# A change to a kernel

A Trainium2 kernel in raw Bass. Each change is traced through the code before it is run; then its result is given, and at the end why.

## The inputs

From the reference program:

~~~python
kernel_name = 'mk_adaln_attn_ffn_d1_seqx_r8_7fd052'
~~~

The reference program's inputs, by name, type and shape:

~~~text
x: float32 [8, 128, 256]
itok_B_0_6: int32 [8]
itok_Bx257_0_4111: int32 [8, 257]
itok_B_37_3939: int32 [8]
L0_cond_W: float32 [256, 256]
L0_cond_A: float32 [8, 16, 256]
L0_cond_Bm: float32 [8, 256, 16]
L0_cond_scalings: float32 [8]
L0_attn_W_in: float32 [8224, 256]
L0_attn_W_out: float32 [256, 2048]
L0_attn_gamma: float32 [2048]
L0_attn_beta: float32 [2048]
L0_attn_D: float32 [32, 64]
L0_cond2_Wq: float32 [256, 256]
L0_cond2_Wk: float32 [128, 256]
L0_cond2_Wv: float32 [128, 256]
L0_cond2_Wo: float32 [256, 256]
L0_cond2_q_norm_scale: float32 [32]
L0_cond2_k_norm_scale: float32 [32]
L0_cond2_k_blocks: float32 [4112, 4, 16, 32]
L0_cond2_v_blocks: float32 [4112, 4, 16, 32]
L0_ffn_w1: float32 [1024, 256]
L0_ffn_w2: float32 [256, 1024]
~~~

## The kernel

This version passes the check below. Parts that the changes do not touch are left out, as marked.

~~~python
from contextlib import ExitStack
import concourse.bass as bass
from concourse import mybir
F32 = mybir.dt.float32
F32R = mybir.dt.float32r
BF16 = mybir.dt.bfloat16
F16 = mybir.dt.float16
I32 = mybir.dt.int32
ALU = mybir.AluOpType
ACT = mybir.ActivationFunctionType
AX = mybir.AxisListType
P = 128
B, T, DM = 8, 128, 256
TOK = B * T
HALF = TOK // 2
KD = DM // P
H, HP = 32, 64
DI = H * HP
NG = 8
GH = H // NG
GW = GH * HP
FT = DI // P
WC = DM + 4
NP = B // 2
PT = 2 * T
RANK_ALL = 128
AH, AG, HD = 8, 4, 32
QK = (AH + AG) * HD
QL = 4
QW = AH * HD
KV = 2 * AG * HD
NBLK, BLK = 257, 16
CACHE_ROWS = 16 * NBLK * BLK
WIN = 128
NKEY = 2 * WIN
FF = 1024
FFT = FF // P
LN_EPS, RMS_EPS, Q_EPS = 1e-5, 1e-6, 1e-5
MAGIC = 12582912.0
HALF_MAGIC = 1536.0
WORD_MAGIC = MAGIC + 0x6600
NEG = -1.0e30
SM_SCALE = 1.0 / 16.0
TWO_PI = 6.283185307179586
TURN = (6.28125, 0.0019350051879882812, 3.019916050561733e-07)
PI_SAFE = 3.1415925
SKIP = 4096.0
SLOTS, LEAD = 17, 8
WROTE = SLOTS - LEAD
TROW = NBLK + LEAD
C_ID, C_EYE, C_JM, C_INV, C_P, C_AD, C_TAB, C_SLOT = 0, 128, 1152, 1408, 1424, 1425, 1426, 1434
C_ORD, C_N = 1434 + SLOTS, 1434 + SLOTS + B
class Count:
    def __init__(self):
        self.base, self.turn, self.per, self.k = 0, None, 0, 0
    def next(self):
        self.k += 1
        return self.now()
    def now(self):
        return self.base + self.k if self.turn is None else self.turn * self.per + (self.base + self.k)
    def enter(self, turn, per):
        self.base, self.turn, self.per, self.k = self.base + self.k, turn, per, 0
    def leave(self, turns):
        assert self.k == self.per, (self.k, self.per)
        self.base, self.turn, self.k = self.base + self.per * turns, None, 0
def build(nc, d, out):
    ctx = ExitStack()
    with ctx:
        def sb(name, shape, dt=F32, where=ctx):
            return where.enter_context(nc.sbuf_tensor(name, shape, dt))
        def sem(name):
            return ctx.enter_context(nc.semaphore(name))
        def sems(names):
            return [sem("s_" + name) for name in names.split()]
        dec_d = nc.dram_tensor("dec_scratch", [H, B, T], F32).ap()
        new_d = nc.dram_tensor("newkv_scratch", [TOK, KV], F32).ap()
# ... lines 77 to 91 left out
        ones = sb("ones", [P, P])
        magic = sb("magic", [P, 3])
        bw = sb("bw", [P, DM])
        sqs = sb("sqs", [P, NP, 2 * PT])
# ... lines 96 to 152 left out
        s_kt, s_kte, s_klo, s_sc, s_max, s_nb, s_exp = sems("kt kte klo sc max nb exp")
        s_pt, s_pte, s_pv, s_o = sems("pt pte pv o")
        s_ao, s_aoe, s_xq, s_xt, s_xte = sems("ao aoe xq xt xte")
        s_h, s_gelu, s_gq, s_gt, s_gte, s_f, s_fin = sems("h gelu gq gt gte f fin")
        s_out = [sem("s_out0"), sem("s_out1")]
        bank = ctx.enter_context(nc.psum_tensor("bank", [P, 8, 512], F32))
# ... lines 159 to 161 left out
        def sb1(name, shape, dt=F32):
            return sb(name, shape, dt, phase1)
# ... lines 164 to 245 left out
        wrms = sb("wrms", [P, 2])
        ident16 = sb("ident16", [P, P], F16)
        xqT = y_flat[:, 13312:13568].bitcast(BF16).rearrange("p (s k n) -> p s k n", s=2, k=KD)
        gq = (fbuf[:, 0:1024], y_flat[:, 10240:11264])
        gqT = fbuf[:, 1024:2048].bitcast(BF16).rearrange("p (s n) -> p s n", s=2)
        o_out = y_flat[:, 13568:14080].rearrange("p (s n) -> p s n", s=2)
        ao_sb = y_flat[:, 14080:14592].rearrange("p (s n) -> p s n", s=2)
        hid = y_flat[:, 8192:10240].rearrange("p (s n) -> p s n", s=2)
        def low_half(words, c):
            return words.bitcast(F16).rearrange("p (n u) -> p n u", u=2)[:, c * P:(c + 1) * P, 0]
        w1 = kv_new[:].rearrange("p b n -> p (b n)")
        w2 = w2_in[:]
        wr = nwt[:]
        def qkv_bank(n):
            return bank[:, 3 if n == B - 1 else 7, :]
        def first_head(n):
            return 0 if n < QL else AH
        def products_before(n):
            return 4 * min(n, QL) + 2 * max(n - QL, 0)
        block = ctx.enter_context(nc.Block())
        def mixer_over(eng):
            eng.wait_ge(s_y, NG * NP + 2)
            eng.wait_ge(s_gate, NG * NP + 2)
            eng.wait_ge(s_sz, NG * NP + 1)
            eng.wait_ge(s_x, NG * NP + 1)
            eng.wait_ge(s_wxz, NG)
        @block.sync
        def _(sp):
# ... lines 274 to 318 left out
            for n in range(B):
                sp.wait_ge(s_fin, n + 1)
                sp.dma_start(out[n], o_out[:, n % 2, :]).then_inc(s_out[n % 2], 16)
            for n in range(2):
                sp.wait_ge(s_out[n], 16 * B // 2)
        @block.gpsimd
        def _(pool):
# ... lines 326 to 329 left out
            for raw, hi, lo, landed, done in ((wbc, wbc_hi, wbc_lo, s_wbc_in, s_wbc), (wxz, wxz_hi, wxz_lo, s_wxz_in, s_wxz)):
                pool.wait_ge(landed, 16)
                nc.gpsimd.tensor_tensor(hi[:], raw[:], zero[:].unsqueeze(2).broadcast_to([P, KD, 512]), ALU.add).then_inc(s_hi, 1)
                pool.wait_ge(s_hi, 1 if raw is wbc else 2)
                nc.gpsimd.tensor_tensor(lo[:], raw[:], hi[:].bitcast(F32), ALU.subtract).then_inc(done, 1)
            step = Count()
            def slots_read():
                pool.wait_ge(s_taddr, 1)
                for b in range(B):
                    nc.gpsimd.indirect_dma_start(wtab[:, b, :], None, d["tables"],
                                                 bass.IndirectOffsetOnAxis(ap=taddr[:, b:b + 1], axis=0),
                                                 bounds_check=B * TROW - 1, oob_is_err=False).then_inc(s_wtab, 16)
            def cache_rows():
# ... lines 343 to 346 left out
                nc.gpsimd.tensor_tensor(key[:], slotf[:], kvsf[:].unsqueeze(1).broadcast_to([P, 2, B]),
                                        ALU.subtract).then_inc(s_slot, 1)
                pool.wait_ge(s_slot, step.next())
                nc.gpsimd.tensor_tensor(chosen, key[:].unsqueeze(3).broadcast_to([P, 2, B, SLOTS]),
                                        slot_no.unsqueeze(1).unsqueeze(1).broadcast_to([P, 2, B, SLOTS]),
                                        ALU.subtract).then_inc(s_slot, 1)
                pool.wait_ge(s_slot, step.next())
                nc.gpsimd.tensor_scalar(chosen, chosen, 0.0, None, ALU.is_equal).then_inc(s_slot, 1)
# ... lines 355 to 372 left out
            def written_spans():
# ... lines 374 to 384 left out
                pool.wait_ge(s_slot, step.next())
                nc.gpsimd.tensor_tensor(key_or[:], key_or[:], key_lo[:], ALU.subtract).then_inc(s_slot, 1)
                pool.wait_ge(s_slot, step.next())
                nc.gpsimd.tensor_tensor(key_or[:], key_or[:], kv15[:].unsqueeze(2).broadcast_to([P, B, WROTE]),
                                        ALU.subtract).then_inc(s_slot, 1)
                pool.wait_ge(s_slot, step.next())
                nc.gpsimd.tensor_tensor(key_or[:], key_or[:], first_order.unsqueeze(2).broadcast_to([P, B, WROTE]),
# ... lines 392 to 397 left out
            def mixed(pairs):
                pool.wait_ge(s_y, pairs + 2)
            def winners(hf):
                def spans(x):
                    return x[:].rearrange("p b n -> p (b n)").unsqueeze(1).broadcast_to([P, B, B * WROTE])
# ... lines 403 to 405 left out
                mixed(4 + 4 * hf)
                nc.gpsimd.tensor_tensor(inside, at, spans(key_lo), ALU.subtract).then_inc(s_slot, 1)
                pool.wait_ge(s_slot, step.next())
                nc.gpsimd.tensor_scalar(inside, inside, 0.0, None, ALU.is_ge).then_inc(s_slot, 1)
                step.next()
                mixed(5 + 4 * hf)
                nc.gpsimd.tensor_tensor(below, at, spans(key_hi), ALU.subtract).then_inc(s_slot, 1)
                pool.wait_ge(s_slot, step.next())
                nc.gpsimd.tensor_scalar(below, below, 0.0, None, ALU.is_lt).then_inc(s_slot, 1)
# ... lines 415 to 438 left out
            def shifted(half):
                pool.wait_ge(s_wb, 1)
                pool.wait_ge(s_xin[half], 16)
                of = x1[:, half * NP:(half + 1) * NP, :]
                nc.gpsimd.tensor_tensor(of, of, rows[:, 1, :].unsqueeze(1).broadcast_to([P, NP, DM]), ALU.add).then_inc(s_xb, 1)
            def cached(b):
                nc.gpsimd.indirect_dma_start(kv_old[:, b, :], None, d["cache"],
                                             bass.IndirectOffsetOnAxis(ap=keyi[:, 0, b:b + 1], axis=0),
                                             bounds_check=CACHE_ROWS - 1, oob_is_err=False).then_inc(s_old, 16)
# ... lines 448 to 469 left out
            def query_products(m):
                pool.wait_ge(s_qqn, m - QL + 1)
                pool.wait_ge(s_qr, 2 * m - 2)
                for t, dst in enumerate((tsin, tcos)):
                    nc.gpsimd.tensor_tensor(
                        dst[:, m % 2, 0:QW].rearrange("p (h e) -> p h e", e=HD),
                        qn[:, m % 2, 0:QW].rearrange("p (h e) -> p h e", e=HD),
                        rot[:, t, m, 0, :, :].rearrange("p u i -> p (u i)").unsqueeze(1).broadcast_to([P, AH, HD]),
                        ALU.mult).then_inc(s_qrot, 1)
            def written(b):
                for hf, dst in enumerate((kv_old, kv_new)):
                    nc.gpsimd.indirect_dma_start(dst[:, b, :], None, new_d,
                                                 bass.IndirectOffsetOnAxis(ap=wini[:, hf, b:b + 1], axis=0),
                                                 bounds_check=TOK - 1, oob_is_err=False).then_inc(s_kv[b], 16)
# ... lines 484 to 495 left out
        def _(act):
# ... lines 497 to 508 left out
            def evict(g, n, u):
                m, half = u % 4, u // 4
                act.wait_ge(s_proj, g * 16 + (n * 16 + u + 17))
                nc.scalar.copy(bcT[:, m, half * HALF:(half + 1) * HALF], bank[:, u % 2, :]).then_inc(s_bc, 1)
            def high_bc(g):
                act.wait_ge(s_wbc_in, g * 16 + 32)
                act.wait_ge(s_proj, g * 16 + 24)
                nc.scalar.copy(wbc_hi[:], wbc[:]).then_inc(s_wbh, 1)
            def high_xz(g):
                act.wait_ge(s_wxz_in, g * 16 + 32)
                act.wait_ge(s_proj, g * 16 + 32)
                nc.scalar.copy(wxz_hi[:], wxz[:]).then_inc(s_wxh, 1)
            def skip(g, p):
                if p == 0:
                    act.wait_ge(s_dnow, g + 1)
                act.wait_ge(s_dx, g * NP + p + 1)
                act.wait_ge(s_y_free, g * NP + p + 1)
                for i in range(2):
                    of = nc.scalar.activation(xd[:, p % 2, i * PT:(i + 1) * PT], bank[:, 7, i * PT:(i + 1) * PT], ACT.Identity,
                                              scale=dnow[:, i:i + 1])
                of.then_inc(s_xd, 1)
            def squared(g, p):
                act.wait_ge(s_gate, g * NP + p + 3)
                act.wait_ge(s_sqs, g * NP + p + 3)
                nc.scalar.activation(ysq[:, p % 2, :].rearrange("p (i n) -> p i n", i=2),
                                     y_T[:, bass.ds(g * 2, 2), p * PT:(p + 1) * PT], ACT.Square).then_inc(s_ysq, 1)
# ... lines 535 to 573 left out
            def deviation(n):
                act.wait_ge(s_var, n + 1)
                nc.scalar.activation(std[:, n:n + 1], nvar[:, n:n + 1], ACT.Sqrt, scale=-1.0).then_inc(s_std, 1)
            def squares(n):
                s = n % 2
                act.wait_ge(s_qkv, n + 1)
                if n >= 2:
                    act.wait_ge(s_msq, n - 1)
                    act.wait_ge(s_newd[s], 16 * (n // 2))
                h0 = first_head(n)
                nc.scalar.activation(sq[:, s, h0 * HD:QK], qkv_bank(n)[:, h0 * HD:QK], ACT.Square).then_inc(s_sq, 1)
                nc.scalar.copy(kvrow[:, s, P:2 * P], qkv_bank(n)[:, QK:512]).then_inc(s_v, 1)
                act.wait_ge(s_msq, n + 1)
                nc.scalar.activation(rms[:, s, h0:AH + AG], msq[:, s, h0:AH + AG], ACT.Sqrt).then_inc(s_rms, 1)
            def query_squares(m):
                s = m % 2
                act.wait_ge(s_q, m - QL + 1)
                if m >= QL + 2:
                    act.wait_ge(s_qmsq, m - QL - 1)
                nc.scalar.activation(sq[:, s, 0:QW], bank[:, m, 0:QW], ACT.Square).then_inc(s_qsq, 1)
                act.wait_ge(s_qmsq, m - QL + 1)
                nc.scalar.activation(rms[:, s, 0:AH], msq[:, s, 0:AH], ACT.Sqrt).then_inc(s_qrms, 1)
            def weights_squared(a):
                w, w_in = ((w1, s_w1in), (w2, s_w2in))[a]
                act.wait_ge(w_in, 16)
                if a:
                    act.wait_ge(s_wss, 1)
                nc.scalar.activation(wr[:, a, :], w, ACT.Square, accum_out=wss[:, a:a + 1]).then_inc(s_wss, 1)
            act.wait_ge(s_ang, 1)
            nc.scalar.activation(trig[:].rearrange("p a b i -> p (a b i)"), rc.rearrange("p a b i -> p (a b i)"),
                                 ACT.Sin).then_inc(s_sin, 1)
            for n in range(B):
                deviation(n)
                if n:
                    squares(n - 1)
                act.wait_ge(s_x1t, n + 1)
                nc.scalar.copy(x1T[:, n, :, :].rearrange("p k n -> p (k n)"), bank[:, 6, 0:DM]).then_inc(s_x1e, 1)
                if n == B - 1:
                    for m in range(2):
                        act.wait_ge(s_qt, m + 1)
                        nc.scalar.copy(kq_hi[:, m, 2 * P:4 * P], bank[:, 1 + m, 0:2 * P]).then_inc(s_qte, 1)
                if n in (1, 2):
                    weights_squared(n - 1)
                if n == 3:
                    act.wait_ge(s_wms, 1)
                    nc.scalar.activation(wsq[:], wms[:], ACT.Sqrt).then_inc(s_wsqrt, 1)
                if n in (4, 5):
                    w = (w1, w2)[n - 4]
                    act.wait_ge(s_wr, 1)
                    act.wait_ge(s_ones, 3)
                    nc.scalar.activation(wr[:, n - 4, :], w, ACT.Identity, bias=magic[:, 0:1],
                                         scale=wrms[:, n - 4:n - 3]).then_inc(s_wq, 1)
                if n in (5, 6):
                    act.wait_ge(s_wclip, n - 4)
                    if n == 6:
                        act.wait_ge(s_ss, NP)
                    nc.scalar.activation((w1q, w2q)[n - 5][:].rearrange("p k n -> p (k n)"), wr[:, n - 5, :], ACT.Identity,
                                         bias=magic[:, 1:2]).then_inc(s_wq, 1)
            squares(B - 1)
            for m in range(QL, B - 1):
                query_squares(m)
            def exps(n):
                s = n % 2
                act.wait_ge(s_nb, n + 2 if n else 1)
                for h in range(AH):
                    if n == 0 and h == AH // 2:
                        act.wait_ge(s_nb, 2)
                    sl = slice(h * NKEY, (h + 1) * NKEY)
                    nc.scalar.activation(nwt[:, s, sl], nwt[:, s, sl], ACT.Exp, bias=nb[:, s, h:h + 1],
                                         scale=SM_SCALE).then_inc(s_exp, 1)
            def keys_out(n):
                act.wait_ge(s_kt, n + 1)
                if n >= 2:
                    act.wait_ge(s_sc, 4 * n - 4)
                w = 2 * P if n < 2 else 4 * P
                nc.scalar.copy(kq_hi[:, n % 2, 0:w], bank[:, 0, 0:w]).then_inc(s_kte, 1)
            def probabilities_out(n, q0, q1):
                for q in range(q0, q1):
                    act.wait_ge(s_pt, 4 * n + q + 1)
                    if n >= 2:
                        act.wait_ge(s_pv, n - 1)
                    nc.scalar.copy(tr[:, n % 2, q * 512:(q + 1) * 512], bank[:, 5 + q % 2, :]).then_inc(s_pte, 1)
            keys_out(0)
            query_squares(B - 1)
            keys_out(1)
            exps(0)
            for n in range(B + 3):
                s = n % 2
                if n < B:
                    probabilities_out(n, 0, 2)
                if 0 <= n - 2 < B:
                    act.wait_ge(s_xt, n - 1)
                    if n >= 4:
                        act.wait_ge(s_h, n - 3)
                    nc.scalar.activation(xqT[:, s, :, :].rearrange("p k n -> p (k n)"), bank[:, 7, 0:P].bitcast(F16), ACT.Identity,
                                         bias=magic[:, 2:3]).then_inc(s_xte, 1)
                if n + 2 < B:
                    keys_out(n + 2)
                if 0 <= n - 1 < B:
                    act.wait_ge(s_ao, n)
                    if n >= 3:
                        act.wait_ge(s_xq, n - 2)
                    nc.scalar.copy(ao_sb[:, 1 - s, :], bank[:, 7, 0:DM]).then_inc(s_aoe, 1)
                if n < B:
                    probabilities_out(n, 2, 4)
                if 0 <= n - 2 < B:
                    if n >= 4:
                        act.wait_ge(s_gq, n - 3)
                    act.wait_ge(s_h, n - 1)
                    nc.scalar.activation(hid[:, s, :], bank[:, 3:5, :].rearrange("p a n -> p (a n)"),
                                         ACT.Gelu, scale=back[:, 0, n - 2:n - 1]).then_inc(s_gelu, 1)
                if n + 1 < B:
                    exps(n + 1)
        @block.vector
        def _(dve):
            step = Count()
            dve.wait_ge(s_front2, 32)
            nc.vector.tensor_copy(adf[:], adi[:]).then_inc(s_dve, 1)
            step.next()
            nc.vector.memset(ones[:], 1.0).then_inc(s_ones, 1)
            nc.vector.memset(magic[:, 0:1], MAGIC).then_inc(s_ones, 1)
            nc.vector.memset(magic[:, 1:2], -MAGIC).then_inc(s_ones, 1)
            nc.vector.memset(magic[:, 2:3], -HALF_MAGIC).then_inc(s_ones, 1)
            dve.wait_ge(s_con, 16)
            dve.wait_ge(s_dve, step.now())
            nc.vector.tensor_scalar(amask[:], adf[:], adapter_of, scal[:, 0:1], ALU.is_equal,
                                    ALU.mult).then_inc(s_dve, 1)
            dve.wait_ge(s_dve, step.next())
            dve.sem_inc(s_x, 1)
            dve.sem_inc(s_sz, 1)
            dve.sem_inc(s_xd, 1)
            dve.sem_inc(s_g, 4)
            dve.sem_inc(s_y_free, 2)
            dve.sem_inc(s_gate, 2)
            def adapted(half):
                dve.wait_ge(s_xa, half + 1)
                nc.vector.tensor_tensor(
                    xam[:, half * HALF:(half + 1) * HALF].rearrange("r (b t) -> r b t", t=T),
                    bank[:, half, :].rearrange("r (b t) -> r b t", t=T),
                    amask[:, half * 4:half * 4 + 4].unsqueeze(2).broadcast_to([P, 4, T]), ALU.mult).then_inc(s_xam, 1)
            def low_part(u):
                m, half = u % 2, u // 2
                sl = slice(half * HALF, (half + 1) * HALF)
                dve.wait_ge(s_h0hi, u + 1)
                nc.vector.tensor_tensor(h0lo[:, m, sl], bank[:, 2 + u, :], h0hi[:, m, sl].bitcast(F32),
                                        ALU.subtract).then_inc(s_h0lo, 1)
            def beta_rows(c0, c1):
                for c in range(c0, c1):
                    if c == 0:
                        dve.wait_ge(s_mid, 32)
                        nc.vector.tensor_scalar(bw[:], woutT[:, 0, 0:DM], gam[:, 1, 0:1], None,
                                                ALU.mult).then_inc(s_bw, 1)
                    else:
                        dve.wait_ge(s_bw, c)
                        nc.vector.scalar_tensor_tensor(bw[:], woutT[:, c, 0:DM], gam[:, 1, c:c + 1], bw[:], ALU.mult,
                                                       ALU.add).then_inc(s_bw, 1)
            adapted(0)
            dve.wait_ge(s_wain, 16)
            nc.vector.tensor_copy(wa_hi[:], wa).then_inc(s_dve, 1)
            dve.wait_ge(s_dve, step.next())
            nc.vector.tensor_tensor(wa_lo[:], wa, wa_hi[:].bitcast(F32), ALU.subtract).then_inc(s_wa, 1)
            adapted(1)
            low_part(0)
            low_part(1)
            beta_rows(0, 5)
            low_part(2)
            low_part(3)
            dve.wait_ge(s_late, 16)
            nc.vector.tensor_scalar(kvs[:], kvl[:], 4, None, ALU.logical_shift_right).then_inc(s_dve, 1)
            step.next()
            nc.vector.tensor_copy(kvf[:], kvl[:]).then_inc(s_dve, 1)
            dve.wait_ge(s_dve, step.next())
            nc.vector.tensor_copy(kvsf[:], kvs[:]).then_inc(s_dve, 1)
            dve.wait_ge(s_dve, step.next())
            nc.vector.tensor_tensor(taddr[:], kvsf[:], table_of, ALU.add).then_inc(s_taddr, 1)
            nc.vector.tensor_scalar(pos[:, 0, :], kvf[:], pcol, -float(WIN), ALU.add, ALU.add).then_inc(s_dve, 1)
            step.next()
            nc.vector.tensor_scalar(pos[:, 1, :], kvf[:], pcol, None, ALU.add).then_inc(s_dve, 1)
            step.next()
            nc.vector.tensor_scalar(thr[:], kvf[:], -1.0, float(WIN), ALU.mult, ALU.add).then_inc(s_dve, 1)
            dve.wait_ge(s_dve, step.next())
            nc.vector.tensor_scalar(thr[:], thr[:], 0.0, None, ALU.max).then_inc(s_dve, 1)
            step.next()
            nc.vector.tensor_scalar(posc[:], pos[:], 0.0, None, ALU.max).then_inc(s_dve, 1)
            dve.wait_ge(s_dve, step.next())
            nc.vector.tensor_copy(posi[:], posc[:]).then_inc(s_dve, 1)
            dve.wait_ge(s_dve, step.next())
            nc.vector.tensor_scalar(slot[:], posi[:], 4, None, ALU.logical_shift_right).then_inc(s_dve, 1)
            step.next()
            nc.vector.tensor_scalar(offi[:], posi[:], BLK - 1, None, ALU.bitwise_and).then_inc(s_dve, 1)
            dve.wait_ge(s_dve, step.next())
            nc.vector.tensor_copy(slotf[:], slot[:]).then_inc(s_dve, 1)
            step.next()
            nc.vector.tensor_copy(offf[:], offi[:]).then_inc(s_taddr, 1)
            dve.wait_ge(s_dec, 4)
            nc.vector.memset(decT[:, :, 0:1], 0.0).then_inc(s_dec0, 1)
            beta_rows(5, FT)
            def scans(g, n, p0, p1):
                for p in range(p0, p1):
                    dve.wait_ge(s_dec_in[p], g * 16 + (n * 16 + 16))
                    of = dec[:, p, :, :].rearrange("p h n -> p (h n)")
                    nc.vector.tensor_tensor_scan(of, of, eye, 0.0, ALU.mult, ALU.add).then_inc(s_scan, 1)
            def skip_scale(g, n):
                dve.wait_ge(s_xd, g * NP + (n * NP + 1))
                nc.vector.tensor_copy(dnow[:], dcol[:, bass.ds(g * 2 + 2 * n, 2)]).then_inc(s_dnow, 1)
            def low_bc(g):
                dve.wait_ge(s_wbh, g + 1)
                nc.vector.tensor_tensor(wbc_lo[:], wbc[:], wbc_hi[:].bitcast(F32), ALU.subtract).then_inc(s_wbc, 1)
            def low_xz(g):
                dve.wait_ge(s_wxh, g + 1)
                nc.vector.tensor_tensor(wxz_lo[:], wxz[:], wxz_hi[:].bitcast(F32), ALU.subtract).then_inc(s_wxz, 1)
            def group(g, more, beside=lambda p: None):
                def products(p):
                    s = p % 2
                    dve.wait_ge(s_y, g * NP + p + 1)
                    dve.wait_ge(s_scan, g * NP + p + 1)
                    dve.wait_ge(s_cb, g * NP + p + 1)
                    for k in range(2):
                        nc.vector.tensor_tensor(
                            gT[:, s, k, :, :].rearrange("s (i e) t -> s e i t", e=2),
                            bank[:, 2 + 2 * s:4 + 2 * s, k * PT:(k + 1) * PT].rearrange("s e (i t) -> s e i t", t=T),
                            dec[:, p, :, k * T:(k + 1) * T].rearrange("s (i e) t -> s e i t", e=2),
                            ALU.mult).then_inc(s_g, 1)
                def finish(p):
                    s = p % 2
                    dve.wait_ge(s_xd, g * NP + p + 2)
                    dve.wait_ge(s_y, g * NP + p + 3)
                    dve.wait_ge(s_gate, g * NP + p + 2)
                    nc.vector.tensor_tensor(ysum[:], bank[:, 6, :], xd[:, s, :], ALU.add).then_inc(s_y_free, 1)
                    dve.wait_ge(s_sz, g * NP + p + 2)
                    dve.wait_ge(s_y_free, g * NP + p + 3)
                    nc.vector.tensor_tensor(y_T[:, bass.ds(g * 2, 2), p * PT:(p + 1) * PT],
                                            ysum[:].rearrange("p (i n) -> p i n", i=2),
                                            sz[:, s, :].rearrange("p (i n) -> p i n", i=2), ALU.mult).then_inc(s_gate, 1)
                def squares_added(p):
                    dve.wait_ge(s_ysq, g * NP + p + 1)
                    dve.wait_ge(s_sqs, g * NP + p + 1)
                    nc.vector.tensor_tensor(sqs[:, p, :], sqs[:, p, :], ysq[:, p % 2, :], ALU.add).then_inc(s_sqs, 1)
# ... lines 812 to 834 left out
            def rows_written(p):
                if p == 1:
                    dve.wait_ge(s_write, 2)
                    for hf in range(2):
                        nc.vector.tensor_reduce(win[:, hf, :], written_by[hf], AX.X, ALU.max).then_inc(s_dve, 1)
                        step.next()
                    dve.wait_ge(s_dve, step.now())
                    nc.vector.tensor_scalar(wz[:], win[:], 0.0, SKIP, ALU.is_equal, ALU.mult).then_inc(s_dve, 1)
                    dve.wait_ge(s_dve, step.next())
                    nc.vector.scalar_tensor_tensor(wini[:], win[:], -1.0, wz[:], ALU.add, ALU.add).then_inc(s_win, 1)
# ... lines 845 to 854 left out
            def normed(n):
# ... lines 856 to 862 left out
                nc.vector.scalar_tensor_tensor(nvar[:, col], mu[:, col], mu[:, col], msn[:, col], ALU.mult,
                                               ALU.subtract).then_inc(s_var, 1)
                dve.wait_ge(s_std, n + 1)
                nc.vector.reciprocal(rstd[:, col], std[:, col]).then_inc(s_dve, 1)
# ... lines 867 to 873 left out
            def angles():
# ... lines 875 to 883 left out
                dve.wait_ge(s_dve, step.next())
                nc.vector.tensor_scalar(kk, ks, MAGIC, None, ALU.subtract).then_inc(s_dve, 1)
                dve.wait_ge(s_dve, step.next())
                for a in range(2):
# ... lines 888 to 949 left out
            def rotate_keys(n):
                s = n % 2
                if n >= 2:
                    dve.wait_ge(s_newd[s], 16 * (n // 2))
                sin3 = tsin[:, s, :].rearrange("p (h u i) -> p h u i", u=2, i=16)
                cos3 = tcos[:, s, :].rearrange("p (h u i) -> p h u i", u=2, i=16)
                k3 = kvrow[:, s, 0:P].rearrange("p (h u i) -> p h u i", u=2, i=16)
                for u, op in ((0, ALU.subtract), (1, ALU.add)):
                    nc.vector.tensor_tensor(k3[:, :, u, :], cos3[:, AH:, u, :], sin3[:, AH:, 1 - u, :], op).then_inc(s_qk, 1)
            def rotate_queries(n):
                s = n % 2
                if n >= QL:
                    dve.wait_ge(s_qrot, 2 * (n - QL) + 2)
                sin3 = tsin[:, s, :].rearrange("p (h u i) -> p h u i", u=2, i=16)
                cos3 = tcos[:, s, :].rearrange("p (h u i) -> p h u i", u=2, i=16)
                q3 = q_all[:, n, :].rearrange("p (h u i) -> p h u i", u=2, i=16)
                for u, op in ((0, ALU.subtract), (1, ALU.add)):
                    nc.vector.tensor_tensor(q3[:, :, u, :], cos3[:, 0:AH, u, :], sin3[:, 0:AH, 1 - u, :], op).then_inc(s_qr, 1)
            angles()
# ... lines 969 to 1009 left out
            dve.wait_ge(s_dve, step.now())
            rotate_keys(B - 1)
            query_norm(QL)
            query_norm(QL + 1)
            for m in range(2):
                dve.wait_ge(s_qte, m + 1)
                nc.vector.tensor_tensor(kq_lo[:, m, 2 * P:4 * P], bank[:, 1 + m, 0:2 * P],
                                        kq_hi[:, m, 2 * P:4 * P].bitcast(F32), ALU.subtract).then_inc(s_qlo, 1)
            nc.vector.tensor_copy(ident16[:], ident).then_inc(s_qall, 1)
            def masked(n):
                s = n % 2
                if n >= 2:
                    dve.wait_ge(s_max, 8 * n - 8)
                nc.vector.tensor_scalar(maskb[:, s, :], jm, thr[:, n:n + 1], NEG, ALU.is_lt,
                                        ALU.mult).then_inc(s_dve, 1)
                dve.wait_ge(s_dve, step.next())
                if n >= 2:
                    dve.wait_ge(s_pt, 4 * n - 4)
                    dve.wait_ge(s_nb, n)
                for h in range(AH):
                    dve.wait_ge(s_sc, 4 * n + h // 2 + 1)
                    nc.vector.tensor_tensor_reduce(
                        out=nwt[:, s, h * NKEY:(h + 1) * NKEY], in0=bank[:, 1 + h // 2, (h % 2) * NKEY:(h % 2 + 1) * NKEY],
                        in1=maskb[:, s, :], scale=1.0, scalar=NEG, op0=ALU.add, op1=ALU.max,
                        accum_out=mx[:, s, h:h + 1]).then_inc(s_max, 1)
                    if n == 0 and h == AH // 2 - 1:
                        dve.wait_ge(s_max, AH // 2)
                        nc.vector.tensor_scalar(nb[:, 0, 0:AH // 2], mx[:, 0, 0:AH // 2], -SM_SCALE, None, ALU.mult).then_inc(s_nb, 1)
                dve.wait_ge(s_max, 8 * n + 8)
                if n >= 2:
                    dve.wait_ge(s_exp, 8 * n - 8)
                h0 = 0 if n else AH // 2
                nc.vector.tensor_scalar(nb[:, s, h0:AH], mx[:, s, h0:AH], -SM_SCALE, None, ALU.mult).then_inc(s_nb, 1)
            def low_keys(n):
                w = 2 * P if n < 2 else 4 * P
                dve.wait_ge(s_kte, n + 1)
                if n >= 2:
                    dve.wait_ge(s_sc, 4 * n - 4)
                nc.vector.tensor_tensor(kq_lo[:, n % 2, 0:w], bank[:, 0, 0:w], kq_hi[:, n % 2, 0:w].bitcast(F32),
                                        ALU.subtract).then_inc(s_klo, 1)
            def quantised(src, dst, which, n, done):
                nc.vector.tensor_reduce(amax[:, which, n:n + 1], src, AX.X, ALU.max, apply_absolute_value=True).then_inc(s_dve, 1)
                dve.wait_ge(s_dve, step.next())
                nc.vector.tensor_scalar(amax[:, which, n:n + 1], amax[:, which, n:n + 1], Q_EPS, 1.0 / 127.0, ALU.max,
                                        ALU.mult).then_inc(s_dve, 1)
                dve.wait_ge(s_dve, step.next())
                nc.vector.reciprocal(qscale[:, which, n:n + 1], amax[:, which, n:n + 1]).then_inc(s_dve, 1)
                step.next()
                nc.vector.tensor_tensor(back[:, which, n:n + 1], amax[:, which, n:n + 1], irms[:, which:which + 1],
                                        ALU.mult).then_inc(s_dve, 1)
                dve.wait_ge(s_dve, step.next())
                nc.vector.tensor_scalar(dst, src, qscale[:, which, n:n + 1], WORD_MAGIC, ALU.mult, ALU.add).then_inc(done, 1)
            dve.wait_ge(s_wq, 4)
            rotate_queries(QL)
            query_norm(QL + 2)
            low_keys(0)
            query_norm(QL + 3)
            masked(0)
            low_keys(1)
            for m in range(QL + 1, B):
                rotate_queries(m)
            for n in range(B + 4):
                s = n % 2
                if 0 <= n - 1 < B:
                    m, t = n - 1, 1 - s
                    dve.wait_ge(s_pv, m + 1)
                    if m:
                        dve.wait_ge(s_o, m)
                    nc.vector.reciprocal(rsum, bank[:, 7, 2 * T:4 * T]).then_inc(s_dve, 1)
                    dve.wait_ge(s_dve, step.next())
                    if m >= 2:
                        dve.wait_ge(s_ao, m - 1)
                    nc.vector.tensor_tensor(oT[:, t, :, :].rearrange("p e n -> p (e n)"), bank[:, 7, 0:2 * T], rsum,
                                            ALU.mult).then_inc(s_o, 1)
                if 0 <= n - 4 < B:
                    m = n - 4
                    dve.wait_ge(s_f, m + 1)
                    if m >= 2:
                        dve.wait_ge(s_out[s], 16 * (m // 2))
                    nc.vector.scalar_tensor_tensor(o_out[:, s, :], bank[:, 0, 0:DM], back[:, 1, m:m + 1], x1[:, m, :],
                                                   ALU.mult, ALU.add).then_inc(s_fin, 1)
                if n + 1 < B:
                    masked(n + 1)
                if n + 2 < B:
                    low_keys(n + 2)
                if 0 <= n - 1 < B:
                    dve.wait_ge(s_aoe, n)
                    if n >= 5:
                        dve.wait_ge(s_xt, n - 4)
                    quantised(ao_sb[:, 1 - s, :], xq[(n - 1) % 4], 0, n - 1, s_xq)
                if 0 <= n - 3 < B:
                    m, t = n - 3, 1 - s
                    dve.wait_ge(s_gt, m + 1)
                    if m >= 2:
                        dve.wait_ge(s_f, m - 1)
                    nc.vector.tensor_scalar(gqT[:, t, :], bank[:, 6, :].bitcast(F16), HALF_MAGIC, None, ALU.subtract).then_inc(s_gte, 1)
                if 0 <= n - 2 < B:
                    dve.wait_ge(s_gelu, n - 1)
                    if n >= 4:
                        dve.wait_ge(s_gt, n - 3)
                    quantised(hid[:, s, :], gq[s], 1, n - 2, s_gq)
        @block.tensor
        def _(pe):
            pe.sem_inc(s_proj, 16)
            pe.sem_inc(s_y, 2)
            for half in range(2):
                hs = slice(half * HALF, (half + 1) * HALF)
                pe.wait_ge(s_xT1, 16) if half else pe.wait_ge(s_front, 16)
                for k in range(KD):
                    if half == 0:
                        pe.wait_ge(s_xT0[k], 16)
                    last = nc.tensor.matmul(bank[:, half, :], aT[:, k, :], xT[:, k, hs],
                                            start=k == 0, stop=k == KD - 1)
                last.then_inc(s_xa, 1)
                pe.wait_ge(s_wc, 16)
                for m in range(2):
                    for k in range(KD):
                        nc.tensor.matmul(bank[:, 2 + 2 * half + m, :], wcT[:, k, m * P:(m + 1) * P], xT[:, k, hs],
                                         start=k == 0, stop=False)
                pe.wait_ge(s_bT, 16)
                pe.wait_ge(s_xam, half + 1)
                for m in range(2):
                    nc.tensor.matmul(bank[:, 2 + 2 * half + m, :], bT[:, m * P:(m + 1) * P], xam[:, hs],
                                     start=False, stop=True).then_inc(s_h0, 1)
            pe.wait_ge(s_wa, 1)
            for half in range(2):
                sl = slice(half * HALF, (half + 1) * HALF)
                pe.wait_ge(s_h0lo, half * 2 + 2)
                for k in range(KD):
                    nc.tensor.matmul(bank[:, 6 + half, :], wa_hi[:, k, :], h0hi[:, k, sl], start=k == 0, stop=False)
                    nc.tensor.matmul(bank[:, 6 + half, :], wa_hi[:, k, :], h0lo[:, k, sl], start=False, stop=False)
                    last = nc.tensor.matmul(bank[:, 6 + half, :], wa_lo[:, k, :], h0hi[:, k, sl],
                                            start=False, stop=k == KD - 1)
                last.then_inc(s_alog, 1)
            def states(g, n, u):
                m, half = u % 4, u // 4
                ms, sl = slice(m * P, (m + 1) * P), slice(half * HALF, (half + 1) * HALF)
                if u == 0:
                    pe.wait_ge(s_wbc, g + (n + 1))
                if u < 2:
                    pe.wait_ge((s_x, s_sz)[u], g * NP + (n * NP + 1))
                else:
                    pe.wait_ge(s_bc, g * 8 + (n * 8 + u - 1))
                for k in range(KD):
                    nc.tensor.matmul(bank[:, u % 2, :], wbc_hi[:, k, ms], h0hi[:, k, sl],
                                     start=k == 0, stop=False)
                    nc.tensor.matmul(bank[:, u % 2, :], wbc_hi[:, k, ms], h0lo[:, k, sl], start=False, stop=False)
                    last = nc.tensor.matmul(bank[:, u % 2, :], wbc_lo[:, k, ms], h0hi[:, k, sl],
                                            start=False, stop=k == KD - 1)
                last.then_inc(s_proj, 1)
            def group(g, more):
                def products(p):
                    s = p % 2
                    if p % 2 == 0:
                        pe.wait_ge(s_bc, g * 8 + 2 * p + 4)
                    pe.wait_ge(s_g, g * B + 2 * p + 2)
                    for b in range(2):
                        ts = slice((2 * p + b) * T, (2 * p + b + 1) * T)
                        for i in range(2):
                            for e in range(2):
                                rows = slice(e * HP, (e + 1) * HP)
                                last = nc.tensor.matmul(bank[:, 2 + 2 * s + e, b * PT + i * T:b * PT + (i + 1) * T],
                                                        bcT[rows, i, ts], bcT[rows, 2 + i, ts], start=True, stop=True)
                    last.then_inc(s_cb, 1)
                def gates(p):
                    if p == 0:
                        pe.wait_ge(s_wxz, g + 1)
                        pe.wait_ge(s_bc, g * 8 + 8)
                    else:
                        pe.wait_ge(s_sz, g * NP + p + 1)
                    pair = slice(p * PT, (p + 1) * PT)
                    for i in range(2):
                        to, zs = bank[:, 1, i * PT:(i + 1) * PT], slice(GW + i * P, GW + (i + 1) * P)
                        for k in range(KD):
                            nc.tensor.matmul(to, wxz_hi[:, k, zs], h0hi[:, k, pair], start=k == 0, stop=False)
                            nc.tensor.matmul(to, wxz_hi[:, k, zs], h0lo[:, k, pair], start=False, stop=False)
                            last = nc.tensor.matmul(to, wxz_lo[:, k, zs], h0hi[:, k, pair], start=False, stop=k == KD - 1)
                    last.then_inc(s_proj, 1)
                def inputs(p):
                    if p:
                        pe.wait_ge(s_x, g * NP + p + 1)
                    for b in range(2):
                        to, ts = bank[:, 0, b * GW:(b + 1) * GW], slice((2 * p + b) * T, (2 * p + b + 1) * T)
                        for k in range(KD):
                            nc.tensor.matmul(to, h0hi[:, k, ts], wxz_hi[:, k, 0:GW], start=k == 0, stop=False)
                            nc.tensor.matmul(to, h0hi[:, k, ts], wxz_lo[:, k, 0:GW], start=False, stop=False)
                            last = nc.tensor.matmul(to, h0lo[:, k, ts], wxz_hi[:, k, 0:GW], start=False, stop=k == KD - 1)
                    last.then_inc(s_proj, 1)
# ... lines 1198 to 1233 left out
            def project(n, c0, c1):
                if c0 == 0:
                    if n >= 2:
                        pe.wait_ge(s_x1, n - 1)
                    pe.wait_ge(s_gate, (NG - 1) * NP + 2)
                for c in range(c0, c1):
                    if c == FT - 2:
                        pe.wait_ge(s_gate, (NG - 1) * NP + n // 2 + 3)
                    last = nc.tensor.matmul(bank[:, 4 + n % 2, 0:DM + 1], y_T[:, c, n * T:(n + 1) * T], woutT[:, c, 0:DM + 1],
                                            start=c == 0, stop=c == FT - 1)
                if c1 == FT:
                    last.then_inc(s_wout, 1)
            def square_sum(n):
                pe.wait_ge(s_sqs, NG * NP + n // 2 + 1)
                for i in range(2):
                    at = i * PT + n % 2 * T
                    last = nc.tensor.matmul(bank[:, n % 2 * 3, 0:1], sqs[:, n // 2, at:at + T], ones[:, 0:1], start=i == 0, stop=i == 1)
                last.then_inc(s_ss, 1)
            def turned(n):
                pe.wait_ge(s_x1, n + 1)
                if n:
                    pe.wait_ge(s_x1e, n)
                for k in range(KD):
                    last = nc.tensor.transpose(bank[:, 6, k * P:(k + 1) * P], x1[:, n, k * P:(k + 1) * P], ident)
                last.then_inc(s_x1t, 1)
            def queries(n):
                for c in range(2):
                    last = nc.tensor.transpose(bank[:, 1 + n, c * P:(c + 1) * P], q_all[:, n, c * P:(c + 1) * P], ident)
                last.then_inc(s_qt, 1)
            def qkv(n):
                pe.wait_ge(s_x1e, n + 1)
                if 0 < n < B - 1:
                    pe.wait_ge(s_qn, n)
                cols = slice(first_head(n) * HD, 512)
                for k in range(KD):
                    last = nc.tensor.matmul(qkv_bank(n)[:, cols], x1T[:, n, k, :], wqkv[:, k, cols],
                                            start=k == 0, stop=k == KD - 1)
                last.then_inc(s_qkv, 1)
            def query_rows(m):
                if m == QL + 1:
                    pe.wait_ge(s_x1, B)
                if m == QL + 2:
                    pe.wait_ge(s_x1e, B)
                if m == QL + 3:
                    pe.wait_ge(s_qn, B - 1)
                for k in range(KD):
                    last = nc.tensor.matmul(bank[:, m, 0:QW], x1T[:, m, k, :], wqkv[:, k, 0:QW], start=k == 0, stop=k == KD - 1)
                last.then_inc(s_q, 1)
# ... lines 1282 to 1308 left out
            def keys(n):
                pe.wait_ge(s_kv[n], 32)
                if n:
                    pe.wait_ge(s_klo, n)
                if n >= 6:
                    pe.wait_ge(s_fin, n - 5)
                if n >= 2:
                    pe.wait_ge(s_qr, 2 * n + 2)
                both = (kv_old[:, n, 0:P], kv_new[:, n, 0:P], q_all[:, n, 0:P], q_all[:, n, P:2 * P])
                for c, src in enumerate(both[0:2] if n < 2 else both):
                    last = nc.tensor.transpose(bank[:, 0, c * P:(c + 1) * P], src, ident)
                last.then_inc(s_kt, 1)
            def scores(n):
                s = n % 2
                pe.wait_ge(s_klo, n + 1)
                if n == 0:
                    pe.wait_ge(s_qlo, 2)
                for e in range(2):
                    for part, (q, k) in enumerate(((kq_hi, kq_hi), (kq_hi, kq_lo), (kq_lo, kq_hi))):
                        for g in range(AG):
                            if n and e == 0 and part == 0:
                                pe.wait_ge(s_max, 8 * n - 8 + 2 * g + 2)
                                if n >= 4 and g == 2:
                                    pe.wait_ge(s_gelu, n - 3)
                            rows = slice(g * HD, (g + 1) * HD)
                            last = nc.tensor.matmul(bank[:, 1 + g, e * NKEY:(e + 1) * NKEY],
                                                    q[rows, s, (2 + e) * P:(3 + e) * P], k[rows, s, 0:NKEY],
                                                    start=part == 0, stop=part == 2)
                            if e == 1 and part == 2:
                                last.then_inc(s_sc, 1)
            pe.wait_ge(s_qn, B)
            pe.wait_ge(s_qqn, 1)
            pe.wait_ge(s_qall, 1)
            keys(0)
            scores(0)
            keys(1)
            pe.wait_ge(s_wo_in, 16)
            pe.wait_ge(s_wq, 4)
            def ffn_input(m):
                pe.wait_ge(s_xq, m + 1)
                pe.wait_ge(s_o, min(m + 2, B))
                for k in range(KD):
                    last = nc.tensor.transpose(bank[:, 7, k * 64:(k + 1) * 64].bitcast(F16), low_half(xq[m % 4], k), ident16[:])
                last.then_inc(s_xt, 1)
            def probabilities(n, q0, q1):
                for q in range(q0, q1):
                    pe.wait_ge(s_exp, 8 * n + 2 * q + 2)
                    if n == 0 and q < 2:
                        pe.wait_ge(s_x1, B)
                        pe.wait_ge(s_x1e, B)
                        pe.wait_ge(s_qqn, q + 2)
                    else:
                        pe.wait_ge(s_pte, 4 * n + q - 1)
                        if q == 1 and n >= 4:
                            pe.wait_ge(s_gte, n - 3)
                    for c in range(4 * q, 4 * q + 4):
                        last = nc.tensor.transpose(bank[:, 5 + q % 2, (c % 4) * P:(c % 4 + 1) * P],
                                                   nwt[:, n % 2, c * P:(c + 1) * P], ident)
                    last.then_inc(s_pt, 1)
            def attention_out(m):
                pe.wait_ge(s_o, m + 1)
                if m:
                    pe.wait_ge(s_xte, m)
                for e in range(2):
                    last = nc.tensor.matmul(bank[:, 7, 0:DM], oT[:, m % 2, e, :], woT[:, e, :], start=e == 0, stop=e == 1)
                last.then_inc(s_ao, 1)
            def hidden(m):
                pe.wait_ge(s_xte, m + 1)
                pe.wait_ge(s_max, 8 * min(m + 4, B))
                for c in range(2):
                    for k in range(KD):
                        last = nc.tensor.matmul(bank[:, 3 + c, :], xqT[:, m % 2, k, :], w1q[:, k, c * 512:(c + 1) * 512],
                                                start=k == 0, stop=k == KD - 1)
                last.then_inc(s_h, 1)
            def rounded(m):
                pe.wait_ge(s_gq, m + 1)
                pe.wait_ge(s_pte, 4 * min(m + 4, B))
                for c in range(FFT):
                    last = nc.tensor.transpose(bank[:, 6, c * 64:(c + 1) * 64].bitcast(F16),
                                               low_half(gq[m % 2], c), ident16[:])
                last.then_inc(s_gt, 1)
            def weighted(n):
                pe.wait_ge(s_pte, 4 * n + 4)
                if n:
                    pe.wait_ge(s_aoe, n)
                else:
                    pe.wait_ge(s_qqn, B - QL)
                for to in range(2):
                    for hf, v in enumerate((kv_old, kv_new)):
                        for g in range(AG):
                            rows = slice(g * HD, (g + 1) * HD)
                            of = v[:, n, P + g * HD:P + (g + 1) * HD] if to == 0 else ones[:, 0:HD]
                            last = nc.tensor.matmul(
                                bank[rows, 7, to * 2 * T:(to + 1) * 2 * T].rearrange("p (e t) -> p e t", e=2), of,
                                tr[:, n % 2, g * 512:(g + 1) * 512].rearrange("p (e f t) -> p f e t", e=2, f=2)[:, hf],
                                start=hf == 0, stop=hf == 1)
                last.then_inc(s_pv, 1)
            def ffn_output(m):
                pe.wait_ge(s_gte, m + 1)
                pe.wait_ge(s_klo, min(m + 6, B))
                for c in range(FFT):
                    last = nc.tensor.matmul(bank[:, 0, 0:DM], gqT[:, m % 2, c * P:(c + 1) * P], w2q[:, c, :],
                                            start=c == 0, stop=c == FFT - 1)
                last.then_inc(s_f, 1)
            for n in range(B + 3):
                if n + 1 < B:
                    scores(n + 1)
                if n < B:
                    probabilities(n, 0, 2)
                if 0 <= n - 2 < B:
                    ffn_input(n - 2)
                if n + 2 < B:
                    keys(n + 2)
                if 0 <= n - 1 < B:
                    attention_out(n - 1)
                if n < B:
                    probabilities(n, 2, 4)
                if 0 <= n - 2 < B:
                    hidden(n - 2)
                if 0 <= n - 3 < B:
                    rounded(n - 3)
                if n < B:
                    weighted(n)
                if 0 <= n - 3 < B:
                    ffn_output(n - 3)
def _layout(i):
    import numpy as np
    c = np.ascontiguousarray
    f = np.float32
    x = i["x"]
    con = np.zeros((P, C_N), f)
    p = np.arange(P)[:, None]
    con[:, C_ID:C_ID + P] = np.eye(P)
    con[:, C_EYE:C_EYE + 1024] = np.tile(np.eye(P), 8)
    j = np.arange(NKEY)[None, :]
    con[:, C_JM:C_JM + NKEY] = np.where((j > p) & (j <= p + WIN), j, -1)
    con[:, C_INV:C_INV + 16] = f(1.0) / np.power(f(10000.0), np.arange(16, dtype=f) / f(16))
    con[:, C_P:C_P + 1] = p
    con[:, C_AD:C_AD + 1] = p // 16
    con[:, C_TAB:C_TAB + B] = np.arange(B) * TROW
    con[:, C_SLOT:C_SLOT + SLOTS] = np.arange(SLOTS) - LEAD
    con[:, C_ORD:C_ORD + B] = np.arange(B) * T + 1
    padded = np.pad(i["itok_Bx257_0_4111"], ((0, 0), (LEAD, SLOTS)))
    def kt(w):
        return c(w.T.reshape(w.shape[1] // P, P, w.shape[0]).transpose(1, 0, 2))
    w_in = i["L0_attn_W_in"]
    parts = [w_in[q * DI:(q + 1) * DI].reshape(NG, GW, DM) for q in range(4)]
    return {
        "con": con,
        "x": c(x),
        "xT": kt(x.reshape(TOK, DM)),
        "wcT": kt(i["L0_cond_W"]),
        "aT": kt(i["L0_cond_A"].reshape(RANK_ALL, DM)),
        "bT": c(i["L0_cond_Bm"].transpose(0, 2, 1).reshape(RANK_ALL, DM)),
        "adapter": c(i["itok_B_0_6"]),
        "scal": c(np.repeat(i["L0_cond_scalings"], 16)[:, None]),
        "wa": kt(np.tile(w_in[4 * DI:], (4, 1))),
        "wxz": c(np.stack([kt(np.concatenate([parts[0][g], parts[1][g]])) for g in range(NG)])),
        "wbc": c(np.stack([kt(np.concatenate([parts[2][g], parts[3][g]])) for g in range(NG)])),
        "dcol": c(i["L0_attn_D"].reshape(FT, P).T),
        "woutT": c(np.concatenate([kt(i["L0_attn_W_out"]), np.ones((P, FT, 1), f), np.zeros((P, FT, WC - DM - 1), f)], 2)),
        "gam": c(np.stack([i["L0_attn_gamma"].reshape(FT, P).T, i["L0_attn_beta"].reshape(FT, P).T], 1)),
        "kv_len": c(i["itok_B_37_3939"]),
        "tables": c(np.stack([padded[:, j:j + TROW] for j in range(SLOTS)], 2).reshape(B * TROW, SLOTS)),
        "cache": c(np.concatenate([i[f"L0_cond2_{n}_blocks"].transpose(0, 2, 1, 3).reshape(CACHE_ROWS, AG * HD)
                                   for n in "kv"], 1)),
        "wqkv": kt(np.concatenate([i["L0_cond2_Wq"].reshape(AG, 2, HD, DM).transpose(1, 0, 2, 3).reshape(DM, DM),
                                   i["L0_cond2_Wk"], i["L0_cond2_Wv"]])),
        "woT": c(i["L0_cond2_Wo"].T.reshape(AG, 2, HD, DM).transpose(0, 2, 1, 3).reshape(P, 2, DM)),
        "nrow": c(np.concatenate([i["L0_cond2_q_norm_scale"], i["L0_cond2_k_norm_scale"]])),
        "w1": kt(i["L0_ffn_w1"]).reshape(P, KD * FF),
        "w2": kt(i["L0_ffn_w2"]).reshape(P, FFT * DM),
    }
def kernel(**inputs):
    import numpy as np
    import concourse.bacc as bacc
    from concourse.bass_utils import run_bass_kernel_spmd as run
    arrays = _layout({k: np.asarray(v) for k, v in inputs.items()})
    nc = bacc.Bacc("TRN2", target_bir_lowering=False, num_devices=1)
    d = {n: nc.dram_tensor(f"in_{n}", a.shape, mybir.dt.from_np(a.dtype), kind="ExternalInput").ap() for n, a in arrays.items()}
    out = nc.dram_tensor("out_x", (B, T, DM), F32, kind="ExternalOutput").ap()
    build(nc, d, out)
    r = run(nc, [{f"in_{n}": a for n, a in arrays.items()}], core_ids=[0])
    return r.results[0]["out_x"]
~~~

## The check

Each version is built for the chip and then run in the instruction-level simulator with its race detector on. The run must end, and the outputs must be finite and agree with the reference within bounds. A version can fail by a data race, a semaphore race, a deadlock, NaN or inf, wrong values, a read of memory that it has not written, or a refusal by the build. The simulator fills memory that was never written with NaN and refuses most reads of bytes that still belong to an earlier tile.

## Change 1, to the kernel above

~~~diff
--- before.py
+++ after.py
@@ -682,6 +682,13 @@
                     act.wait_ge(s_h, n - 1)
                     nc.scalar.activation(hid[:, s, :], bank[:, 3:5, :].rearrange("p a n -> p (a n)"),
                                          ACT.Gelu, scale=back[:, 0, n - 2:n - 1]).then_inc(s_gelu, 1)
+                if 0 <= n - 3 < B:
+                    m = n - 3
+                    act.wait_ge(s_gt, m + 1)
+                    if m >= 2:
+                        act.wait_ge(s_f, m - 1)
+                    nc.scalar.activation(gqT[:, 1 - s, :], bank[:, 6, :].bitcast(F16), ACT.Identity,
+                                         bias=magic[:, 2:3]).then_inc(s_gte, 1)
                 if n + 1 < B:
                     exps(n + 1)
         @block.vector
@@ -1097,12 +1104,6 @@
                     if n >= 5:
                         dve.wait_ge(s_xt, n - 4)
                     quantised(ao_sb[:, 1 - s, :], xq[(n - 1) % 4], 0, n - 1, s_xq)
-                if 0 <= n - 3 < B:
-                    m, t = n - 3, 1 - s
-                    dve.wait_ge(s_gt, m + 1)
-                    if m >= 2:
-                        dve.wait_ge(s_f, m - 1)
-                    nc.vector.tensor_scalar(gqT[:, t, :], bank[:, 6, :].bitcast(F16), HALF_MAGIC, None, ALU.subtract).then_inc(s_gte, 1)
                 if 0 <= n - 2 < B:
                     dve.wait_ge(s_gelu, n - 1)
                     if n >= 4:
~~~

### Trace

1. Hunks, in order.
   - ACT loop: after the Gelu and before `exps(n + 1)`, a block for m = n - 3 waits on `s_gt` and `s_f`, reads `bank[:, 6, :]` as F16, writes `gqT[:, 1 - s, :]` with bias `magic[:, 2:3]`, and increments `s_gte`.
   - DVE loop: the `tensor_scalar` doing that conversion goes, with its waits `s_gt >= m + 1` and `s_f >= m - 1`.

2. Operand legality. `bank[:, 6, :]` is 512 fp32, so 1024 F16 per partition. `gqT` is 1024 words viewed as BF16 and split in two, so each slot holds 1024. ScalarE may read PSUM in any dtype at an element-aligned address, as the Trainium skill's PSUM page states, and the write goes to SBUF. Shapes match.

3. Are the values the same? `WORD_MAGIC` puts 0x6600 + q in the low half of each word, which as F16 is 1536 + q. The old op subtracted 1536. The new one computes 1 * in + bias with `nc.vector.memset(magic[:, 2:3], -HALF_MAGIC)`. Both are exact in fp32, and |q| <= 127 is exact in bf16. Identity adds no approximation that matters at these integers: `xqT` already takes the same form.

4. Is `magic[:, 2:3]` written before ACT reads it? The memset is near the head of the DVE stream. ACT's first new read is at n = 3, after `act.wait_ge(s_gt, 1)`. That follows PE's `pe.wait_ge(s_gq, 1)`, which follows DVE work far past the memset, with many `s_dve` waits between. Ordered.

5. Slot and trip count. At n = 3, m = 0 and 1 - s = 0; at n = 6, m = 3 and the slot is 1; at n = 10, m = 7 and the slot is 1. `ffn_output` reads `gqT[:, m % 2, ...]`, the same slot. ACT's `range(B + 3)` reaches n = 10, so all eight conversions occur and `s_gte` ends at 8.

6. Can the `gqT` write overtake a reader? For m = 2 the slot was read by `ffn_output(0)`. The moved wait `s_f >= 1` covers it; for m = 7, `s_f >= 6` covers `ffn_output(5)`. Closed by `act.wait_ge(s_f, m - 1)`.

7. First use of `fbuf[:, 1024:2048]` by ACT. Earlier users of those bytes lie partly in left-out lines. Before, DVE's own order plus PE's history protected the write. Now ACT inherits PE's history through `s_gt >= 1`, and PE waited on `s_gq >= 1`, the last DVE op of iteration 2. The printed DVE work between that and the old site (`oT`, `masked(4)`, `low_keys(5)`, `quantised` of ao) names no `fbuf`. No ordering visible here is lost.

8. Bank 6. The writers are `rounded` and `probabilities` with odd q. After `rounded(n - 3)`, the next odd q is q = 1 of iteration n + 1, which waits `s_gte >= n - 2`, the count of this conversion. At n = 4 that is `s_gte >= 1`. Once probabilities end, `rounded(m)` follows `ffn_output(m - 1)`, which waited `s_gte >= m`. ACT's own reads of bank 6 precede it on its FIFO. No collision remains.

9. Does the removal expose DVE? The later `quantised` into `gq[s]` keeps its own `s_gt >= n - 3`. The `o_out` op keeps `s_f >= m + 1`. Neither relied on the removed waits.

10. Could ACT block in a cycle? ACT at n waits `s_gt >= n - 2`, from PE's `rounded(n - 3)` in iteration n.
    - That needs `s_gq >= n - 2`, from DVE iteration n - 1, which needs the Gelu of ACT iteration n - 1, and `s_pte` 4(n + 1), issued earlier in ACT iteration n.
    - PE before it: `scores(n + 1)` needs `s_max` 8n + 8 and `s_klo` n + 2, both from DVE n - 1. `hidden(n - 2)` needs `masked(n + 1)`, which needs `s_exp` 8n, from ACT n - 2. `keys(n + 2)` needs `s_fin` n - 3, through `ffn_output(n - 4)` and so `s_gte` n - 3, from ACT n - 1.
    - Nothing there needs `exps(n + 1)`. At n = 3 and n = 10 the chain is the same or shorter. No cycle.

11. Semaphores. `s_gte` now has increments from ACT only in the printed lines, still one per m and waited on by PE in rising counts. The unchanged thresholds are met by exactly the intended increment.

12. Weighing. No fault is found. The riskiest new access is ACT's read of bank 6 beside PE's later transposes; `pe.wait_ge(s_gte, n - 3)` in `probabilities` closes it. A small doubt remains over unseen uses of `fbuf`. The forecast is a pass.

Verdict before the run: it passes the check (chance of passing: 94 in 100).

### Result

The version failed with a data race.

~~~text
PsumBankConflict: PSUM bank conflict (core 0): PE WRITE(bank) and the earlier DVE READ(bank) both use PSUM bank 0, partitions 0-31, and nothing orders them: the earlier instruction is DVE instruction #659 and engine PE is only synchronized with DVE instructions through #658.
Prior Instruction I-2394 : DVE TensorScalarPtr wait:S[s_out1]>=16 out=[dt.float32@y_T_set+13824:[[16384, 128], [1, 256]]] in=[dt.float32@bank_set:[[4096, 128], [1, 256]], dt.float32@back_set+11:[[16, 128], [1, 1]], dt.float32@x1_set+768:[[2048, 128], [1, 256]]] op0=AluOpType.mult reverse0=False op1=AluOpType.add reverse1=False apply_transpose=False is_tensor_scalar_addr=False is_scalar_tensor_tensor=True is_tensor_tensor_scan=False negate_second_output=False  update:S[s_fin]++1
Current Instruction I-4150 :  PE Matmult wait:S[s_klo]>=8 out=[dt.float32@bank_set:[[4096, 128], [1, 256]]] in=[dt.bfloat16@sqs_set:[[4096, 128], [1, 256]], dt.bfloat16@y_T_set+14336:[[32768, 128], [1, 128]]] start_tensor_calc=True stop_tensor_calc=False tile_size=(128, 128) tile_position=(0, 0) 
~~~

## Trying a fix

PE's write to bank 0 is unordered after DVE #659's read. `back_set+11`, `x1_set+768` and `S[s_out1]>=16` identify that read as the `o_out` op for m = 3; the Matmult is `ffn_output(4)`'s first. Formerly `s_gte` came from DVE, after `o_out(m - 1)` in the same DVE iteration, so `pe.wait_ge(s_gte, m + 1)` also ordered this read. Moving that increment to ACT removed the ordering. For m = 1, 2, `keys(6)` and `keys(7)` wait on `s_fin`; for m = 3, `hidden(4)` waits `s_max` 64, after `o_out(2)`. In iteration 7, `s_o >= 7` only reaches the op before `o_out(3)`. `ffn_output(5)` to `ffn_output(7)` lack the ordering too. Each `ffn_output(m)` needs `s_fin >= m`; waiting there covers all and leaves the conversion on ACT.

~~~diff
--- before.py
+++ after.py
@@ -1408,4 +1408,6 @@
                 pe.wait_ge(s_gte, m + 1)
                 pe.wait_ge(s_klo, min(m + 6, B))
+                if m:
+                    pe.wait_ge(s_fin, m)
                 for c in range(FFT):
                     last = nc.tensor.matmul(bank[:, 0, 0:DM], gqT[:, m % 2, c * P:(c + 1) * P], w2q[:, c, :],
~~~

The count `s_fin >= m` means that `o_out(m - 1)` has finished reading bank 0 before `ffn_output(m)` overwrites it. That DVE op needs `ffn_output(m - 1)` and `weighted(m + 2)`, both earlier on PE, so no cycle appears. The other printed uses of DVE results on PE keep waits of their own, such as `s_max`, `s_klo`, `s_o` and `s_gq`. A hidden fault in later iterations or left-out lines remains possible but unlikely. Chance of passing: 94 in 100.

The patched version passed the check.

The run confirms that the `s_fin` wait cures the conflict on bank 0 and that nothing else in the check fails; the patched version was not run on a chip. The conversion stays on ACT. By the printed waits, `s_fin` adds order only from `ffn_output(4)` on, where it is needed; for m = 1 to 3 it repeats order that existed. The run did not test that narrower form.

## Why change 1 failed

The rule is that of the Trainium skill's PSUM page: two engines must not use one bank and quadrant at the same time. A TensorE write beside a VectorE read there raises `PSUM_COLLISION` on a chip, and the read may return wrong data. Before the change, DVE program order, with the `o_out` op ahead of the op that increments `s_gte`, kept the write after the read; the moved op's waits on ACT, `s_gt` and `s_f`, come from PE and cannot.

The trace in hindsight. Step 9 asked whether the removal exposes DVE and wrongly found nothing. Its sentence "Neither relied on the removed waits." is true, but the step checked only the waits that left DVE, not what PE had learned from the increment that left with them.

Step 7's "No ordering visible here is lost" holds for the first write to `gqT`, at n = 3, which is all it looked at; it says nothing of bank 0 in later iterations. Step 11 counted `s_gte` values without asking what else its PE waiters needed. Step 12's "No fault is found" and its forecast are false for the same reason, and the access at risk was DVE's read of bank 0, not ACT's read of bank 6.

No step visited `ffn_output`'s write to bank 0. Its own printed waits were `s_gte` and `s_klo`; setting them against `nc.vector.scalar_tensor_tensor(o_out[:, s, :], bank[:, 0, 0:DM], ...)` for m = 3 shows the gap. Step 10 met `s_fin` in `keys(n + 2)`, but that wait ends with `keys(7)`, at `s_fin` >= 2.

Step 8 also slips: by its own formula, n = 4 gives `s_gte` >= 2; the value 1 belongs to n = 3, whose next odd q is in `probabilities(4, 0, 2)`. Its conclusion for bank 6 stands.

To carry over. When an instruction that increments a semaphore moves to another engine, list for each waiter the earlier work of the old engine that the wait also covered. For every buffer or PSUM bank of that work that the waiter later reads or overwrites, check that another wait still orders it, and add one where none does.
